# A change to a kernel

A Trainium2 kernel in Tile for eight cores. Each change is traced through the code before it is run; then its result is given, and at the end why.

## The inputs

From the reference program:

~~~python
kernel_name = 'mk_xattn_ffn_d1_seqx_r4_265f0b'
~~~

The reference program's inputs, by name, type and shape, before any split over the cores:

~~~text
x: bfloat16 [8, 112, 512]
ctx_512: bfloat16 [8, 375, 128]
L0_xattn_Wq: bfloat16 [512, 512]
L0_xattn_Wkv_expand: bfloat16 [1024, 128]
L0_xattn_Wout: bfloat16 [512, 512]
L0_ffn_gate_weight: bfloat16 [8, 512]
L0_ffn_gate_up_weights: bfloat16 [8, 704, 512]
L0_ffn_down_weights: bfloat16 [8, 512, 352]
L0_ffn_shared_gate_up: bfloat16 [1408, 512]
L0_ffn_shared_down: bfloat16 [512, 704]
~~~

## The kernel

This version passes the check below. Lines that stand in the diff are not repeated here, as marked.

~~~python
# ... lines 1 to 9 stand in the diff
L = 128
F = 352
E = 8
# ... lines 13 to 18 stand in the diff
SCALE = 1.0 / (32.0 ** 0.5)
EPS = 1e-5
GROUPS = [list(range(8))]
ALL = ("core_a", "core_b", "hbm")
def input_shard_spec():
    return {
        "x": (ALL, None, None),
        "ctx_512": (ALL, None, None),
        "L0_ffn_gate_up_weights": (ALL, None, None),
        "L0_ffn_down_weights": (ALL, None, None),
        "L0_ffn_shared_gate_up": (ALL, None),
        "L0_ffn_shared_down": (None, ALL),
    }
def kernel(tc, ins, outs):
    nc = tc.nc
    out = outs[0]
    with tc.sbuf_pool(name="sb", bufs=1) as sb, tc.psum_pool(name="ps", bufs=1) as ps:
        _body(tc, nc, ins, out, sb, ps)
def _body(tc, nc, ins, out, sb, ps):
    V, S, G, PE = nc.vector, nc.scalar, nc.gpsimd, nc.tensor
    def bank(dt=F32, name="bk"):
        return ps.tile([128, 512 if dt == F32 else 1024], dt, name=name, tag="bank", bufs=7)
    def cast(eng, o, i):
        if eng == "v":
# ... lines 43 to 342 stand in the diff
            for g in range(2):
# ... lines 344 to 359 stand in the diff
            for f in range(3):
# ... lines 361 to 378 stand in the diff
~~~

## The check

Each version is built for the chip and then run in the instruction-level simulator with its race detector on. The run must end, and the outputs must be finite and agree with the reference within bounds. A version can fail by a data race, a semaphore race, a deadlock, NaN or inf, wrong values, a read of memory that it has not written, or a refusal by the build. The simulator fills memory that was never written with NaN and refuses most reads of bytes that still belong to an earlier tile. Tile gives a tile its slot at its first write; tiles of one tag take their slots in the order in which the code first writes them, while other ready work may be reordered; a deadlock over slots is found when the kernel is built. The race detector takes semaphore waits and drains, with what follows from them, as order. Queue order serves between TensorE's matmuls and transposes, except in the row-tile case below; on another engine it does not order a compute instruction's write after an earlier compute instruction's read, whatever the distance. It also counts as data races, when nothing orders them, two engines on one PSUM bank and 32-partition quadrant, reads included; two matmuls from different row tiles of one tiling mode into one bank and quadrant; and two Pool instructions in which different Q7 cores both read or both write the same 16 partitions, the cores being counted from each operand's start partition. A wait on an engine's compute instruction covers its earlier compute instructions. Most reads of SBUF or PSUM bytes last written under another tensor's name are refused, padding included.

## Change 1, to the kernel above

~~~diff
--- before.py
+++ after.py
@@ -1,9 +1,11 @@
 from concourse import mybir, bass
 BF = mybir.dt.bfloat16
 F32 = mybir.dt.float32
+I32 = mybir.dt.int32
 ACTF = mybir.ActivationFunctionType
 ALU = mybir.AluOpType
 AX = mybir.AxisListType
+ET = mybir.EngineType
 T = 112
 H = 512
 NH = 16
@@ -13,6 +15,9 @@
 SL = 14
 NT = 4
 CAP = SL * NT
+HS = CAP // 2
+NS = E * HS
+PAY = 4 * CAP + 2
 FT = (128, 128, 96)
 FO = (0, 128, 256)
 NEG = -1e30
@@ -43,300 +48,46 @@
             V.tensor_copy(o, i)
         else:
             S.copy(o, i)
-    x = sb.tile([T, H], BF, name="x")
-    nc.sync.dma_start(out=x[:], in_=ins["x"][0])
-    ctx = sb.tile([T, L], BF, name="ctx")
-    nc.scalar.dma_start(out=ctx[:], in_=ins["ctx_512"][0, 0:T, :])
-    wkv = sb.tile([128, 8, L], BF, name="wkv")
-    nc.scalar.dma_start(out=wkv[:], in_=ins["L0_xattn_Wkv_expand"].rearrange("(a p) l -> p a l", p=128))
-    wq = sb.tile([128, 4, H], BF, name="wq")
-    nc.sync.dma_start(out=wq[:], in_=ins["L0_xattn_Wq"].rearrange("(a p) l -> p a l", p=128))
-    gw = sb.tile([E, H], BF, name="gw")
-    nc.scalar.dma_start(out=gw[:], in_=ins["L0_ffn_gate_weight"][:, :])
-    wo = sb.tile([128, 4, H], BF, name="wo")
-    nc.sync.dma_start(out=wo[:], in_=ins["L0_xattn_Wout"].rearrange("(a p) l -> p a l", p=128))
-    sgu = sb.tile([88, 2, H], BF, name="sgu")
-    nc.sync.dma_start(out=sgu[:], in_=ins["L0_ffn_shared_gate_up"].rearrange("(a p) l -> p a l", p=88))
-    sdn = sb.tile([128, 4, 88], BF, name="sdn")
-    nc.sync.dma_start(out=sdn[:], in_=ins["L0_ffn_shared_down"].rearrange("(a p) l -> p a l", p=128))
-    wgu = sb.tile([128, 2, 3, H], BF, name="wgu")
-    gu_in = ins["L0_ffn_gate_up_weights"][0].rearrange("(g f) h -> g f h", g=2)
-    for g in range(2):
-        nc.sync.dma_start(out=wgu[:, g, 0:2, :], in_=gu_in[g, 0:256, :].rearrange("(t p) h -> p t h", p=128))
-        nc.sync.dma_start(out=wgu[0:96, g, 2, :], in_=gu_in[g, 256:352, :])
-    wdn = sb.tile([128, 4, F], BF, name="wdn")
-    nc.sync.dma_start(out=wdn[:], in_=ins["L0_ffn_down_weights"][0].rearrange("(a p) l -> p a l", p=128))
-    S.preload_act_table_set("natural_log_exp_and_others")
-    epst = sb.tile([128, 1], F32, name="epst")
-    G.memset(epst[:], EPS)
-    ident = sb.tile([128, 128], BF, name="ident")
-    G.memset(ident[:], 1.0)
-    G.affine_select(out=ident[:], in_=ident[:], pattern=[[-1, 128]], compare_op=ALU.is_equal,
-                    fill=0.0, base=0, channel_multiplier=1)
-    mS = sb.tile([T, T], BF, name="mS")
-    G.memset(mS[:], 0.0)
-    G.affine_select(out=mS[:], in_=mS[:], pattern=[[-1, T]], compare_op=ALU.is_ge,
-                    fill=NEG, base=0, channel_multiplier=1)
-    mT = sb.tile([T, T], BF, name="mT")
-    G.memset(mT[:], 0.0)
-    G.affine_select(out=mT[:], in_=mT[:], pattern=[[1, T]], compare_op=ALU.is_ge,
-                    fill=NEG, base=0, channel_multiplier=-1)
-    ones = sb.tile([128, 32], BF, name="ones")
-    G.memset(ones[:], 1.0)
-    up = sb.tile([T, T], BF, name="up")
-    G.memset(up[:], 1.0)
-    G.affine_select(out=up[:], in_=up[:], pattern=[[1, T]], compare_op=ALU.is_gt,
-                    fill=0.0, base=0, channel_multiplier=-1)
-    iot = sb.tile([T, CAP], BF, name="iot")
-    G.iota(iot[:], pattern=[[1, CAP]], base=-128, channel_multiplier=0, allow_small_or_imprecise_dtypes=True)
-    shw = sb.tile([128, 1216], BF, name="shw")
-    G.memset(shw[:, 704:1216], 0.0)
-    def norm_stats(src, nm):
-        st = sb.tile([T, 6], F32, name=nm + "st")
-        V.bn_stats(st[:], src)
-        mv = sb.tile([T, 2], F32, name=nm + "mv")
-        V.bn_aggr(mv[:], st[:])
-        rs = sb.tile([T, 1], F32, name=nm + "rs")
-        ln = sb.tile([T, 1], F32, name=nm + "ln")
-        S.activation(ln[:], mv[:, 1:2], ACTF.Ln, bias=epst[0:T, :])
-        S.activation(rs[:], ln[:], ACTF.Exp, scale=-0.5)
-        return mv, rs
-    mv1, rs1 = norm_stats(x[:], "l1")
-    xn = sb.tile([T, H], BF, name="xn")
-    V.tensor_scalar(xn[:], x[:], mv1[:, 0:1], rs1[:], ALU.subtract, ALU.mult)
-    tb = bank(BF, "tb")
-    PE.transpose(tb[:, 0:T], ctx[:], ident[0:T, 0:T])
-    ctxT = sb.tile([L, T], BF, name="ctxT")
-    cast("v", ctxT[:], tb[:, 0:T])
-    tkv = bank(BF, "tkv")
-    for a in range(8):
-        PE.transpose(tkv[:, a * 128:(a + 1) * 128], wkv[:, a, :], ident[:])
-    wkvT = sb.tile([L, 1024], BF, name="wkvT")
-    cast("s", wkvT[:, 0:512], tkv[:, 0:512])
-    cast("s", wkvT[:, 512:1024], tkv[:, 512:1024])
-    kps = bank(name="kps")
-    for c in range(4):
-        PE.matmul(kps[:, c * T:(c + 1) * T], lhsT=wkvT[:, c * 128:(c + 1) * 128], rhs=ctxT[:], start=True, stop=True)
-    kT = sb.tile([128, 4, T], BF, name="kT")
-    cast("s", kT[:].rearrange("p a b -> p (a b)"), kps[:, 0:4 * T])
-    vps = bank(name="vps")
-    PE.matmul(vps[0:T, :], lhsT=ctxT[:], rhs=wkvT[:, 512:1024], start=True, stop=True)
-    vv = sb.tile([T, H], BF, name="vv")
-    cast("s", vv[:], vps[0:T, :])
-    txn = bank(BF, "txn")
-    for k in range(4):
-        PE.transpose(txn[:, k * T:(k + 1) * T], xn[:, k * 128:(k + 1) * 128], ident[0:T, 0:T])
-    xnT = sb.tile([128, 4, T], BF, name="xnT")
-    cast("v", xnT[:].rearrange("p a b -> p (a b)"), txn[:, 0:4 * T])
-    wqT = sb.tile([128, 4, H], BF, name="wqT")
-    for kk in range(2):
-        tw = bank(BF, "tw")
-        for j in range(2):
-            for a in range(4):
-                PE.transpose(tw[:, j * 512 + a * 128: j * 512 + (a + 1) * 128],
-                             wq[:, a, (2 * kk + j) * 128:(2 * kk + j + 1) * 128], ident[:])
-        cast("v", wqT[:, 2 * kk, :], tw[:, 0:512])
-        cast("s", wqT[:, 2 * kk + 1, :], tw[:, 512:1024])
-    qps = bank(name="qps")
-    for c in range(4):
-        for k in range(4):
-            PE.matmul(qps[:, c * T:(c + 1) * T], lhsT=wqT[:, k, c * 128:(c + 1) * 128], rhs=xnT[:, k, :],
-                      start=(k == 0), stop=(k == 3))
-    qT = sb.tile([128, 4, T], BF, name="qT")
-    cast("v", qT[:].rearrange("p a b -> p (a b)"), qps[:, 0:4 * T])
-    mSb = mS[:].unsqueeze(1).to_broadcast([T, 4, T])
-    mTb = mT[:].unsqueeze(1).to_broadcast([T, 4, T])
-    nm = sb.tile([T, 4, 4], BF, name="nm")
-    for j in range(4):
-        s = bank(name="s")
-        sv = s[0:T, 0:4 * T].rearrange("p (a b) -> p a b", a=4)
-        PE.matmul(sv, lhsT=ident[0:T, 0:T], rhs=mSb, start=True, stop=False)
-        for c in range(4):
-            PE.matmul(sv[:, c, :], lhsT=qT[32 * j:32 * j + 32, c, :], rhs=kT[32 * j:32 * j + 32, c, :],
-                      start=False, stop=(c == 3))
-        V.tensor_reduce(nm[:, j, :], sv, axis=AX.X, op=ALU.max, negate=True)
-    pT = sb.tile([T, 4, 4, T], BF, name="pT")
-    for j in range(4):
-        s = bank(name="st")
-        sv = s[0:T, 0:4 * T].rearrange("p (a b) -> p a b", a=4)
-        PE.matmul(sv, lhsT=ident[0:T, 0:T], rhs=mTb, start=True, stop=False)
-        for c in range(4):
-            PE.matmul(sv[:, c, :], lhsT=kT[32 * j:32 * j + 32, c, :], rhs=qT[32 * j:32 * j + 32, c, :],
-                      start=False, stop=False)
-        for c in range(4):
-            PE.matmul(sv[:, c, :], lhsT=nm[:, j, c:c + 1].to_broadcast([T, T]), rhs=ident[0:T, 0:T],
-                      start=False, stop=(c == 3))
-        S.activation(pT[:, j, :, :], sv, ACTF.Exp, scale=SCALE)
-    dps = bank(name="dps")
-    ops_ = bank(name="ops")
-    for j in range(4):
-        PE.matmul(dps[32 * j:32 * j + 32, 0:4 * T], lhsT=ones[0:T, :], rhs=pT[:, j, :, :].rearrange("p a b -> p (a b)"),
-                  start=True, stop=True)
-    for c in range(4):
-        for j in range(4):
-            h = 4 * c + j
-            PE.matmul(ops_[32 * j:32 * j + 32, c * T:(c + 1) * T], lhsT=vv[:, 32 * h:32 * h + 32],
-                      rhs=pT[:, j, c, :], start=True, stop=True)
-    rd = sb.tile([128, 4 * T], F32, name="rd")
-    oT = sb.tile([128, 4, T], BF, name="oT")
-    V.reciprocal(rd[:], dps[:, 0:4 * T])
-    V.tensor_tensor(oT[:].rearrange("p a b -> p (a b)"), rd[:], ops_[:, 0:4 * T], ALU.mult)
-    woT = sb.tile([128, 4, H], BF, name="woT")
-    for kk in range(2):
-        tw = bank(BF, "two")
-        for j in range(2):
-            for a in range(4):
-                PE.transpose(tw[:, j * 512 + a * 128: j * 512 + (a + 1) * 128],
-                             wo[:, a, (2 * kk + j) * 128:(2 * kk + j + 1) * 128], ident[:])
-        cast("s", woT[:, 2 * kk, :], tw[:, 0:512])
-        cast("v", woT[:, 2 * kk + 1, :], tw[:, 512:1024])
-    tx = bank(BF, "tx")
-    for k in range(4):
-        PE.transpose(tx[:, k * T:(k + 1) * T], x[:, k * 128:(k + 1) * 128], ident[0:T, 0:T])
-    xT = sb.tile([128, 4, T], BF, name="xT")
-    cast("s", xT[:].rearrange("p a b -> p (a b)"), tx[:, 0:4 * T])
-    gst = sb.tile([E, 6], F32, name="gst")
-    V.bn_stats(gst[:], gw[:])
-    gmv = sb.tile([E, 2], F32, name="gmv")
-    V.bn_aggr(gmv[:], gst[:])
-    gcf = sb.tile([E, H], F32, name="gcf")
-    V.tensor_scalar(gcf[:], gw[:], gmv[:, 0:1], None, ALU.subtract)
-    ghl = sb.tile([E, 2, H], BF, name="ghl")
-    V.tensor_copy(ghl[:, 0, :], gcf[:])
-    V.tensor_tensor(ghl[:, 1, :], gcf[:], ghl[:, 0, :], ALU.subtract)
-    tg = bank(BF, "tg")
-    for k in range(4):
-        for i in range(2):
-            PE.transpose(tg[:, k * 16 + i * 8: k * 16 + i * 8 + 8], ghl[:, i, k * 128:(k + 1) * 128], ident[0:E, 0:E])
-    gT = sb.tile([128, 4, 2, E], BF, name="gT")
-    cast("v", gT[:].rearrange("p a b c -> p (a b c)"), tg[:, 0:64])
-    gwo_ps = bank(name="gwo_ps")
-    for m in range(4):
-        for a in range(4):
-            for i in range(2):
-                PE.matmul(gwo_ps[:, m * 8:m * 8 + 8], lhsT=wo[:, a, m * 128:(m + 1) * 128], rhs=gT[:, a, i, :],
-                          start=(a == 0 and i == 0), stop=(a == 3 and i == 1))
-    gwo = sb.tile([128, 4, E], BF, name="gwo")
-    cast("v", gwo[:].rearrange("p a b -> p (a b)"), gwo_ps[:, 0:32])
-    lps = bank(name="lps")
-    for k in range(4):
-        for i in range(2):
-            PE.matmul(lps[0:T, 0:8], lhsT=xT[:, k, :], rhs=gT[:, k, i, :], start=(k == 0 and i == 0), stop=False)
-    for c in range(4):
-        PE.matmul(lps[0:T, 0:8], lhsT=oT[:, c, :], rhs=gwo[:, c, :], start=False, stop=(c == 3))
-    x1 = ps.tile([128, 512], F32, name="x1")
-    PE.matmul(x1[0:T, :], lhsT=ident[0:T, 0:T], rhs=x[:], start=True, stop=False)
-    for c in range(4):
-        PE.matmul(x1[0:T, :], lhsT=oT[:, c, :], rhs=woT[:, c, :], start=False, stop=(c == 3))
-    lg = sb.tile([T, E], F32, name="lg")
-    V.tensor_copy(lg[:], lps[0:T, 0:8])
-    m8 = sb.tile([T, E], F32, name="m8")
-    V.max(m8[:], lg[:])
-    mask = sb.tile([T, E], BF, name="mask")
-    V.tensor_scalar(mask[:], lg[:], m8[:, 1:2], None, ALU.is_ge)
-    pps = bank(name="pps")
-    PE.matmul(pps[0:T, 0:8], lhsT=up[:], rhs=mask[:], start=True, stop=True)
-    mv2, rs2 = norm_stats(x1[0:T, :], "l2")
-    xn2 = sb.tile([T, H], BF, name="xn2")
-    nmr = sb.tile([T, 1], F32, name="nmr")
-    V.tensor_scalar(nmr[:], mv2[:, 0:1], rs2[:], -1.0, ALU.mult, ALU.mult)
-    S.activation(xn2[:, 0:256], x1[0:T, 0:256], ACTF.Identity, bias=nmr[:], scale=rs2[:])
-    posm = sb.tile([T, E], BF, name="posm")
-    V.scalar_tensor_tensor(posm[:], mask[:], -128.0, pps[0:T, 0:8], ALU.mult, ALU.add)
-    pm = sb.tile([T, E, CAP], BF, name="pm")
-    V.tensor_tensor(pm[:], iot[:].unsqueeze(1).to_broadcast([T, E, CAP]),
-                    posm[:].unsqueeze(2).to_broadcast([T, E, CAP]), ALU.is_equal)
-    S.activation(xn2[:, 256:512], x1[0:T, 256:512], ACTF.Identity, bias=nmr[:], scale=rs2[:])
-    snd = sb.tile([128, E, 4, CAP], BF, name="snd")
-    for k in range(4):
-        d = bank(name="d")
-        PE.matmul(d[:, 0:E * CAP], lhsT=xn2[:, k * 128:(k + 1) * 128], rhs=pm[:].rearrange("p a b -> p (a b)"),
-                  start=True, stop=True)
-        cast("sv"[k % 2], snd[:, :, k, :], d[:, 0:E * CAP].rearrange("p (a b) -> p a b", a=E))
-    rcv = sb.tile([128, E, 4, CAP], BF, name="rcv")
+    def flat(ap):
+        return ap.rearrange("p a b -> p (a b)")
+    rcv = sb.tile([128, E, PAY], BF, name="rcv")
     yr = sb.tile([T, NT, H], BF, name="yr")
     shT = sb.tile([128, 8, 1216], BF, name="shT")
-    ts = bank(BF, "ts")
-    for k in range(4):
-        for r in range(2):
-            PE.transpose(ts[:, k * 176 + r * 88: k * 176 + r * 88 + 88], sgu[:, r, k * 128:(k + 1) * 128],
-                         ident[0:88, 0:88])
-    cast("s", shw[:, 0:704], ts[:, 0:704])
-    ts2 = bank(BF, "ts2")
-    for a in range(4):
-        PE.transpose(ts2[0:88, a * 128:(a + 1) * 128], sdn[:, a, :], ident[:])
-    V.tensor_scalar(shw[0:88, 704:1216], ts2[0:88, 0:512], 0.5, None, ALU.mult)
-    with tc.collective(replica_groups=GROUPS, shared_outs=[shT[:]], sems=1) as cc:
-        inc = cc.remote_dma_broadcast_einops(shT[:], shw[:], remote_sem=cc.sems[0], repeat="R p f -> S p R f")
-        cc.wait_inc(cc.sems[0], inc, acquire=[shT[:]])
+    res = sb.tile([T, H], BF, name="res")
+    gat = sb.tile([T, 2, 8, H // 2], BF, name="gat")
+    xn2 = sb.tile([T, H], BF, name="xn2")
+    mask = sb.tile([T, E], BF, name="mask")
+    posm = sb.tile([T, E], BF, name="posm")
+    comb = sb.tile([T, E], BF, name="comb")
+    x1 = ps.tile([128, 512], F32, name="x1")
+    fli = sb.tile([1, 1], I32, name="fli")
     wguT = sb.tile([128, 4, 2, F], BF, name="wguT")
-    for k in range(4):
-        tw = bank(BF, "twg")
-        for g in range(2):
-            for t in range(3):
-                PE.transpose(tw[:, g * F + FO[t]: g * F + FO[t] + FT[t]], wgu[0:FT[t], g, t, k * 128:(k + 1) * 128],
-                             ident[0:FT[t], 0:FT[t]])
-        cast("sv"[k % 2], wguT[:, k, :, :].rearrange("p a b -> p (a b)"), tw[:, 0:2 * F])
     wdT = sb.tile([128, 3, H], BF, name="wdT")
-    for t in range(3):
-        tw = bank(BF, "twd")
-        for a in range(4):
-            PE.transpose(tw[0:FT[t], a * 128:(a + 1) * 128], wdn[:, a, FO[t]:FO[t] + FT[t]], ident[:])
-        if t == 1:
-            V.tensor_scalar(wdT[0:FT[t], t, :], tw[0:FT[t], 0:512], 0.5, None, ALU.mult)
-        else:
-            S.mul(wdT[0:FT[t], t, :], tw[0:FT[t], 0:512], 0.5)
-    with tc.collective(replica_groups=GROUPS, shared_outs=[rcv[:]], sems=1) as cc:
-        inc = cc.remote_dma_broadcast_einops(rcv[:], snd[:], remote_sem=cc.sems[0], rearrange="R p S k s -> S p R k s")
-        cc.wait_inc(cc.sems[0], inc, acquire=[rcv[:]])
-    nb = sb.tile([T, 1], F32, name="nb")
-    V.tensor_scalar(nb[:], m8[:, 0:1], rs2[:], -1.0, ALU.mult, ALU.mult)
-    ex = sb.tile([T, E], F32, name="ex")
-    sm = sb.tile([T, 1], F32, name="sm")
-    S.activation(ex[:], lg[:], ACTF.Exp, bias=nb[:], scale=rs2[:], accum_out=sm[:])
-    rsm = sb.tile([T, 1], F32, name="rsm")
-    V.reciprocal(rsm[:], sm[:])
-    comb = sb.tile([T, E], BF, name="comb")
-    V.scalar_tensor_tensor(comb[:], ex[:], rsm[:], mask[:], ALU.mult, ALU.mult)
-    pw = sb.tile([T, NT, E, SL], BF, name="pw")
-    V.tensor_tensor(pw[:].rearrange("p t e a -> p e t a"), pm[:].rearrange("p e (t a) -> p e t a", t=NT),
-                    comb[:].unsqueeze(2).unsqueeze(3).to_broadcast([T, E, NT, SL]), ALU.mult)
-    tp = bank(BF, "tp")
-    for t in range(NT):
-        PE.transpose(tp[0:T, t * T:(t + 1) * T], pw[:, t, :, :].rearrange("p e a -> p (e a)"), ident[0:T, 0:T])
-    pwT = sb.tile([T, NT, T], BF, name="pwT")
-    cast("s", pwT[:].rearrange("p a b -> p (a b)"), tp[0:T, 0:NT * T])
-    t2 = bank(BF, "t2")
-    for k in range(4):
-        PE.transpose(t2[:, k * T:(k + 1) * T], xn2[:, k * 128:(k + 1) * 128], ident[0:T, 0:T])
-    xn2T = sb.tile([128, 4, T], BF, name="xn2T")
-    cast("s", xn2T[:].rearrange("p a b -> p (a b)"), t2[:, 0:4 * T])
-    sact = sb.tile([88, 8, T], BF, name="sact")
-    for i2 in range(2):
-        gb = bank(name="sg")
-        ub = bank(name="su")
-        for i in range(4):
-            ii = 4 * i2 + i
-            for k in range(4):
-                o = k * 176 + 88 * (ii % 2)
-                PE.matmul(gb[0:88, i * T:(i + 1) * T], lhsT=shT[:, ii // 2, o:o + 88], rhs=xn2T[:, k, :],
-                          start=(k == 0), stop=(k == 3))
-            for k in range(4):
-                o = k * 176 + 88 * (ii % 2)
-                PE.matmul(ub[0:88, i * T:(i + 1) * T], lhsT=shT[:, 4 + ii // 2, o:o + 88], rhs=xn2T[:, k, :],
-                          start=(k == 0), stop=(k == 3))
-        th = sb.tile([88, 4 * T], F32, name="sth", bufs=2)
-        S.activation(th[:], gb[0:88, 0:4 * T], ACTF.Tanh, scale=0.5)
-        tm = sb.tile([88, 4 * T], F32, name="stm", bufs=2)
-        V.scalar_tensor_tensor(tm[:], th[:], 1.0, gb[0:88, 0:4 * T], ALU.add, ALU.mult)
-        V.tensor_tensor(sact[:, 4 * i2:4 * i2 + 4, :].rearrange("p a b -> p (a b)"), tm[:], ub[0:88, 0:4 * T], ALU.mult)
-    for i in range(8):
-        PE.matmul(x1[0:T, :], lhsT=sact[:, i, :], rhs=shT[0:88, i, 704:1216], start=False, stop=(i == 7),
-                  skip_group_check=True)
-    HS = CAP // 2
-    ysb = sb.tile([T, NT, H], BF, name="ysb")
-    NS = E * HS
-    for hf in range(2):
+    ident = sb.tile([128, 128], BF, name="ident")
+    iot = sb.tile([T, 2, CAP], BF, name="iot")
+    def slots(rd):
+        pm = sb.tile([T, E, CAP], BF, name="pm", tag="pm", bufs=1)
+        V.tensor_tensor(pm[:], iot[:, rd, :].unsqueeze(1).to_broadcast([T, E, CAP]),
+                        posm[:].unsqueeze(2).to_broadcast([T, E, CAP]), ALU.is_equal)
+        return pm
+    def fill(pm, snd):
+        for k in range(4):
+            d = bank(name="d")
+            PE.matmul(d[:, 0:E * CAP], lhsT=xn2[:, k * 128:(k + 1) * 128], rhs=flat(pm[:]), start=True, stop=True)
+            cast("sv"[k % 2], snd[:, :, k * CAP:(k + 1) * CAP],
+                 d[:, 0:E * CAP].rearrange("p (a b) -> p a b", a=E))
+    def slot_weights(pm):
+        pw = sb.tile([T, NT, E, SL], BF, name="pw", tag="pw", bufs=1)
+        V.tensor_tensor(pw[:].rearrange("p t e a -> p e t a"), pm[:].rearrange("p e (t a) -> p e t a", t=NT),
+                        comb[:].unsqueeze(2).unsqueeze(3).to_broadcast([T, E, NT, SL]), ALU.mult)
+        tp = bank(BF, "tp")
+        for t in range(NT):
+            PE.transpose(tp[0:T, t * T:(t + 1) * T], pw[:, t, :, :].rearrange("p e a -> p (e a)"), ident[0:T, 0:T])
+        pwT = sb.tile([T, NT, T], BF, name="pwT", tag="pwT", bufs=1)
+        cast("s", flat(pwT[:]), tp[0:T, 0:NT * T])
+        return pwT
+    def expert(hf, ysb):
+        rv = rcv[:, :, 0:4 * CAP].rearrange("p r (k s) -> p r k s", k=4)
         acts = []
         for f in range(3):
             gu = bank(name="gu")
@@ -344,16 +95,16 @@
                 for k in range(4):
                     PE.matmul(gu[0:FT[f], g * NS:(g + 1) * NS].rearrange("p (a b) -> p a b", a=E),
                               lhsT=wguT[:, k, g, FO[f]:FO[f] + FT[f]],
-                              rhs=rcv[:, :, k, hf * HS:(hf + 1) * HS], start=(k == 0), stop=(k == 3))
-            th = sb.tile([128, NS], F32, name="eth", bufs=3)
-            S.activation(th[0:FT[f], :], gu[0:FT[f], 0:NS], ACTF.Tanh, scale=0.5)
-            tm = sb.tile([128, NS], F32, name="etm", bufs=3)
-            V.scalar_tensor_tensor(tm[0:FT[f], :], th[0:FT[f], :], 1.0, gu[0:FT[f], 0:NS], ALU.add, ALU.mult)
-            ac = sb.tile([128, 2, E, SL], BF, name="eac", bufs=6)
+                              rhs=rv[:, :, k, hf * HS:(hf + 1) * HS], start=(k == 0), stop=(k == 3))
+            sg = sb.tile([128, NS], F32, name="esg", tag="esg", bufs=3)
+            S.activation(sg[0:FT[f], :], gu[0:FT[f], 0:NS], ACTF.Silu)
+            ac = sb.tile([128, 2, E, SL], BF, name="eac", tag="eac", bufs=6)
             V.tensor_tensor(ac[0:FT[f]].rearrange("p t r a -> p r t a"),
-                            tm[0:FT[f], :].rearrange("p (r t a) -> p r t a", r=E, t=2),
+                            sg[0:FT[f], :].rearrange("p (r t a) -> p r t a", r=E, t=2),
                             gu[0:FT[f], NS:2 * NS].rearrange("p (r t a) -> p r t a", r=E, t=2), ALU.mult)
             acts.append(ac)
+        return acts
+    def down(hf, acts, ysb):
         for t2_ in range(2):
             t = 2 * hf + t2_
             y = bank(name="y")
@@ -361,18 +112,375 @@
                 PE.matmul(y[0:T, :], lhsT=acts[f][0:FT[f], t2_, :, :].rearrange("p r a -> p (r a)"),
                           rhs=wdT[0:FT[f], f, :], start=(f == 0), stop=(f == 2))
             cast("sv"[t2_], ysb[:, t, :], y[0:T, :])
-        with tc.collective(replica_groups=GROUPS, shared_outs=[yr[:]], sems=1) as cc:
-            inc = cc.remote_dma_broadcast_einops(yr[:, 2 * hf:2 * hf + 2, :], ysb[:, 2 * hf:2 * hf + 2, :],
-                                                 remote_sem=cc.sems[0],
-                                                 rearrange="R (S a) t f -> S (R a) t f", sizes={"S": 8})
-            cc.wait_inc(cc.sems[0], inc, acquire=[yr[:, 2 * hf:2 * hf + 2, :]])
-    res = sb.tile([T, H], BF, name="res")
-    gat = sb.tile([T, 8, H], BF, name="gat")
-    for t in range(NT):
-        PE.matmul(x1[0:T, :], lhsT=pwT[:, t, :], rhs=yr[:, t, :], start=False, stop=(t == NT - 1), skip_group_check=True)
-    cast("s", res[:, 0:256], x1[0:T, 0:256])
-    cast("v", res[:, 256:512], x1[0:T, 256:512])
-    with tc.collective(replica_groups=GROUPS, shared_outs=[gat[:]], sems=1) as cc:
-        inc = cc.remote_dma_broadcast_einops(gat[:], res[:], remote_sem=cc.sems[0], repeat="R p f -> S p R f")
-        cc.wait_inc(cc.sems[0], inc, acquire=[gat[:]])
-    nc.sync.dma_start(out=out[:].rearrange("b t h -> t b h"), in_=gat[:])
+    def send_y(cc, sem, hf, ysb):
+        inc = cc.remote_dma_broadcast_einops(yr[:, 2 * hf:2 * hf + 2, :], ysb[:, 2 * hf:2 * hf + 2, :],
+                                             remote_sem=sem, rearrange="R (S a) t f -> S (R a) t f", sizes={"S": 8})
+        cc.wait_inc(sem, inc, acquire=[yr[:, 2 * hf:2 * hf + 2, :]])
+    def combine(pwT, t, lo, hi, last):
+        PE.matmul(x1[0:T, lo:hi], lhsT=pwT[:, t, :], rhs=yr[:, t, lo:hi], start=False, stop=last,
+                  skip_group_check=True)
+    def gather(cc, sem, hf):
+        inc = cc.remote_dma_broadcast_einops(gat[:, hf], res[:, hf * 256:(hf + 1) * 256], remote_sem=sem,
+                                             repeat="R p f -> S p R f")
+        cc.wait_inc(sem, inc, acquire=[gat[:, hf]])
+    def store(hf):
+        nc.sync.dma_start(out=out[:, :, hf * 256:(hf + 1) * 256].rearrange("b t h -> t b h"), in_=gat[:, hf])
+    with tc.manual_schedule(engines={ET.PE, ET.Activation, ET.DVE, ET.SP}):
+        x = sb.tile([T, H], BF, name="x")
+        nc.sync.dma_start(out=x[:], in_=ins["x"][0])
+        ctx = sb.tile([T, L], BF, name="ctx")
+        nc.sync.dma_start(out=ctx[:], in_=ins["ctx_512"][0, 0:T, :])
+        wkv = sb.tile([128, 4, 2, L], BF, name="wkv")
+        nc.sync.dma_start(out=wkv[:], in_=ins["L0_xattn_Wkv_expand"].rearrange("(a p b) l -> p a b l", p=128, b=2))
+        wq = sb.tile([128, 4, H], BF, name="wq")
+        nc.sync.dma_start(out=wq[:], in_=ins["L0_xattn_Wq"].rearrange("(a p) l -> p a l", p=128))
+        sgu = sb.tile([88, 2, H], BF, name="sgu")
+        nc.sync.dma_start(out=sgu[:], in_=ins["L0_ffn_shared_gate_up"].rearrange("(a p) l -> p a l", p=88))
+        sdn = sb.tile([128, 4, 88], BF, name="sdn")
+        nc.sync.dma_start(out=sdn[:], in_=ins["L0_ffn_shared_down"].rearrange("(p a) l -> p a l", a=4))
+        gw = sb.tile([E, H], BF, name="gw")
+        nc.sync.dma_start(out=gw[:], in_=ins["L0_ffn_gate_weight"][:, :])
+        wo = sb.tile([128, 4, H], BF, name="wo")
+        nc.sync.dma_start(out=wo[:], in_=ins["L0_xattn_Wout"].rearrange("(a p) l -> p a l", p=128))
+        wgu = sb.tile([128, 2, 3, H], BF, name="wgu")
+        gu_in = ins["L0_ffn_gate_up_weights"][0].rearrange("(g f) h -> g f h", g=2)
+        for g in range(2):
+            nc.sync.dma_start(out=wgu[:, g, 0:2, :], in_=gu_in[g, 0:256, :].rearrange("(t p) h -> p t h", p=128))
+        nc.sync.dma_start(out=wgu[0:96, :, 2, :], in_=gu_in[:, 256:352, :].rearrange("g p h -> p g h"))
+        wdn = sb.tile([128, 4, F], BF, name="wdn")
+        nc.sync.dma_start(out=wdn[:], in_=ins["L0_ffn_down_weights"][0].rearrange("(a p) l -> p a l", p=128))
+        S.preload_act_table_set("natural_log_exp_and_others")
+        G.memset(ident[:], 1.0)
+        G.affine_select(out=ident[:], in_=ident[:], pattern=[[-1, 128]], compare_op=ALU.is_equal,
+                        fill=0.0, base=0, channel_multiplier=1)
+        epst = sb.tile([128, 1], F32, name="epst")
+        G.memset(epst[:], EPS)
+        mS = sb.tile([T, T], BF, name="mS")
+        G.memset(mS[:], 0.0)
+        G.affine_select(out=mS[:], in_=mS[:], pattern=[[-1, T]], compare_op=ALU.is_ge,
+                        fill=NEG, base=0, channel_multiplier=1)
+        vv = sb.tile([T, NH, 33], BF, name="vv")
+        G.memset(vv[:, :, 32:33], 1.0)
+        mT = sb.tile([T, T], BF, name="mT")
+        G.memset(mT[:], 0.0)
+        G.affine_select(out=mT[:], in_=mT[:], pattern=[[1, T]], compare_op=ALU.is_ge,
+                        fill=NEG, base=0, channel_multiplier=-1)
+        shw = sb.tile([128, 1216], BF, name="shw")
+        G.memset(shw[:, 704:1216], 0.0)
+        ones = sb.tile([T, 128], BF, name="ones")
+        G.memset(ones[:], 1.0)
+        up = sb.tile([T, T], BF, name="up")
+        G.memset(up[:], 1.0)
+        G.affine_select(out=up[:], in_=up[:], pattern=[[1, T]], compare_op=ALU.is_gt,
+                        fill=0.0, base=0, channel_multiplier=-1)
+        for rd in range(2):
+            G.iota(iot[:, rd, :], pattern=[[1, CAP]], base=-128 + rd * CAP, channel_multiplier=0,
+                   allow_small_or_imprecise_dtypes=True)
+        snd = sb.tile([128, E, PAY], BF, name="snd")
+        G.memset(snd[:, :, 4 * CAP:PAY], 0.0)
+        for i in range(7):
+            PE.matmul(x1[:, :].rearrange("p (a b) -> p a b", a=4), lhsT=ident[:],
+                      rhs=ident[:].unsqueeze(1).to_broadcast([128, 4, 128]), start=True, stop=True)
+        st1 = sb.tile([T, 6], F32, name="st1")
+        V.bn_stats(st1[:], x[:])
+        mv1 = sb.tile([T, 2], F32, name="mv1")
+        V.bn_aggr(mv1[:], st1[:])
+        ln1 = sb.tile([T, 1], F32, name="ln1")
+        S.activation(ln1[:], mv1[:, 1:2], ACTF.Ln, bias=epst[0:T, :])
+        rs1 = sb.tile([T, 1], F32, name="rs1")
+        S.activation(rs1[:], ln1[:], ACTF.Exp, scale=-0.5)
+        tx = bank(BF, "tx")
+        for k in range(4):
+            PE.transpose(tx[:, k * T:(k + 1) * T], x[:, k * 128:(k + 1) * 128], ident[0:T, 0:T])
+        tb = bank(BF, "tb")
+        PE.transpose(tb[:, 0:T], ctx[:], ident[0:T, 0:T])
+        ctxT = sb.tile([L, T], BF, name="ctxT")
+        cast("v", ctxT[:], tb[:, 0:T])
+        xn = sb.tile([T, H], BF, name="xn")
+        V.tensor_scalar(xn[:], x[:], mv1[:, 0:1], rs1[:], ALU.subtract, ALU.mult)
+        xT = sb.tile([128, 4, T], BF, name="xT")
+        cast("s", flat(xT[:]), tx[:, 0:4 * T])
+        tkv = bank(BF, "tkv")
+        for a in range(4):
+            for b in range(2):
+                PE.transpose(tkv[:, (2 * a + b) * 128:(2 * a + b + 1) * 128], wkv[:, a, b, :], ident[:])
+        wkvT = sb.tile([L, 4, 2, 128], BF, name="wkvT")
+        cast("s", wkvT[:, 0:2].rearrange("l a b p -> l (a b p)"), tkv[:, 0:512])
+        cast("v", wkvT[:, 2:4].rearrange("l a b p -> l (a b p)"), tkv[:, 512:1024])
+        txn = bank(BF, "txn")
+        for k in range(4):
+            PE.transpose(txn[:, k * T:(k + 1) * T], xn[:, k * 128:(k + 1) * 128], ident[0:T, 0:T])
+        xnT = sb.tile([128, 4, T], BF, name="xnT")
+        cast("v", flat(xnT[:]), txn[:, 0:4 * T])
+        kps = bank(name="kps")
+        for c in range(4):
+            PE.matmul(kps[:, c * T:(c + 1) * T],
+                      lhsT=wkvT[:, c // 2, :, 64 * (c % 2):64 * (c % 2) + 64].rearrange("l b p -> l p b"),
+                      rhs=ctxT[:], start=True, stop=True)
+        kT = sb.tile([128, 4, T], BF, name="kT")
+        cast("s", flat(kT[:]), kps[:, 0:4 * T])
+        vps = bank(name="vps")
+        PE.matmul(vps[0:T, :].rearrange("t (a p b) -> t a p b", a=2, p=128), lhsT=ctxT[:],
+                  rhs=wkvT[:, 2:4].rearrange("l a b p -> l a p b"), start=True, stop=True)
+        cast("v", vv[:, :, 0:32], vps[0:T, :].rearrange("t (h d) -> t h d", h=NH))
+        wqT = sb.tile([128, 4, H], BF, name="wqT")
+        for kk in range(2):
+            tw = bank(BF, "tw")
+            for j in range(2):
+                for a in range(4):
+                    PE.transpose(tw[:, j * 512 + a * 128: j * 512 + (a + 1) * 128],
+                                 wq[:, a, (2 * kk + j) * 128:(2 * kk + j + 1) * 128], ident[:])
+                cast("vs"[j], wqT[:, 2 * kk + j, :], tw[:, j * 512:(j + 1) * 512])
+        qps = bank(name="qps")
+        for c in range(4):
+            for k in range(4):
+                PE.matmul(qps[:, c * T:(c + 1) * T], lhsT=wqT[:, k, c * 128:(c + 1) * 128], rhs=xnT[:, k, :],
+                          start=(k == 0), stop=(k == 3))
+        qT = sb.tile([128, 4, T], BF, name="qT")
+        cast("v", flat(qT[:]), qps[:, 0:4 * T])
+        ts = bank(BF, "ts")
+        for k in range(4):
+            for r in range(2):
+                PE.transpose(ts[:, k * 176 + r * 88: k * 176 + r * 88 + 88], sgu[:, r, k * 128:(k + 1) * 128],
+                             ident[0:88, 0:88])
+        cast("s", shw[:, 0:704], ts[:, 0:704])
+        ts2 = bank(BF, "ts2")
+        for a in range(4):
+            PE.transpose(ts2[0:88, a * 128:(a + 1) * 128], sdn[:, a, :], ident[:])
+        cast("s", shw[0:88, 704:1216], ts2[0:88, 0:512])
+        gj = sb.tile([E, H], F32, name="gj")
+        gm = sb.tile([E, 1], F32, name="gm")
+        S.activation(gj[:], gw[:], ACTF.Identity, scale=1.0 / H, accum_out=gm[:])
+        gcf = sb.tile([E, H], F32, name="gcf")
+        G.tensor_scalar(gcf[:], gw[:], gm[:], None, ALU.subtract)
+        ghl = sb.tile([E, 2, H], BF, name="ghl")
+        G.tensor_copy(ghl[:, 0, :], gcf[:])
+        G.tensor_tensor(ghl[:, 1, :], gcf[:], ghl[:, 0, :], ALU.subtract)
+        with tc.collective(replica_groups=GROUPS, shared_outs=[shT[:], rcv[:], yr[:], gat[:]], sems=6) as cc:
+            inc = cc.remote_dma_broadcast_einops(shT[:], shw[:], remote_sem=cc.sems[0], repeat="R p f -> S p R f")
+            cc.wait_inc(cc.sems[0], inc, acquire=[shT[:]])
+            mSb = mS[:].unsqueeze(1).to_broadcast([T, 4, T])
+            mTb = mT[:].unsqueeze(1).to_broadcast([T, 4, T])
+            nm = sb.tile([T, 4, 4], BF, name="nm")
+            sts = []
+            def smax(j):
+                s = bank(name="s")
+                sv = s[0:T, 0:4 * T].rearrange("p (a b) -> p a b", a=4)
+                PE.matmul(sv, lhsT=ident[0:T, 0:T], rhs=mSb, start=True, stop=False)
+                for c in range(4):
+                    PE.matmul(sv[:, c, :], lhsT=qT[32 * j:32 * j + 32, c, :], rhs=kT[32 * j:32 * j + 32, c, :],
+                              start=False, stop=(c == 3))
+                V.tensor_reduce(nm[:, j, :], sv, axis=AX.X, op=ALU.max, negate=True)
+            def strans(j):
+                s = bank(name="st")
+                sv = s[0:T, 0:4 * T].rearrange("p (a b) -> p a b", a=4)
+                PE.matmul(sv, lhsT=ident[0:T, 0:T], rhs=mTb, start=True, stop=False)
+                for c in range(4):
+                    PE.matmul(sv[:, c, :], lhsT=kT[32 * j:32 * j + 32, c, :], rhs=qT[32 * j:32 * j + 32, c, :],
+                              start=False, stop=False)
+                sts.append(sv)
+            pT = sb.tile([T, 4, 4, T], BF, name="pT")
+            def sexp(j):
+                sv = sts[j]
+                for c in range(4):
+                    PE.matmul(sv[:, c, :], lhsT=nm[:, j, c:c + 1].to_broadcast([T, T]), rhs=ident[0:T, 0:T],
+                              start=False, stop=(c == 3))
+                S.activation(pT[:, j, :, :], sv, ACTF.Exp, scale=SCALE)
+            wov = wo[:].rearrange("p a (c j d) -> p a j c d", c=4, j=4)
+            woT = sb.tile([128, 4, H], BF, name="woT")
+            twos = []
+            def wot(j):
+                if j % 2 == 0:
+                    twos.append(bank(BF, "two"))
+                for a in range(4):
+                    PE.transpose(twos[-1][:, (j % 2) * 512 + a * 128: (j % 2) * 512 + (a + 1) * 128],
+                                 wov[:, a, j], ident[:])
+            def woe(eng, j):
+                cast(eng, woT[:, j, :], twos[j // 2][:, (j % 2) * 512:(j % 2) * 512 + 512])
+            rd_ = sb.tile([T, 4, 4], F32, name="rd")
+            on = sb.tile([T, 4, 4, 32], BF, name="on")
+            oT = sb.tile([128, 4, T], BF, name="oT")
+            obs = []
+            tob = []
+            def av(j):
+                if j % 2 == 0:
+                    obs.append(bank(name="ob"))
+                ov = obs[-1][0:T, (j % 2) * 132:(j % 2) * 132 + 132].rearrange("q (c d) -> q c d", c=4)
+                for c in range(4):
+                    PE.matmul(ov[:, c, :], lhsT=pT[:, j, c, :], rhs=vv[:, 4 * c + j, :], start=True, stop=True)
+                V.reciprocal(rd_[:, j, :], ov[:, :, 32])
+                V.tensor_tensor(on[:, j], ov[:, :, 0:32], rd_[:, j, :].unsqueeze(2).to_broadcast([T, 4, 32]), ALU.mult)
+            def ot(j, eng):
+                if j == 0:
+                    tob.append(bank(BF, "tob"))
+                PE.transpose(tob[0][:, j * T:(j + 1) * T], on[:, j].rearrange("q c d -> q (c d)"), ident[0:T, 0:T])
+                cast(eng, oT[:, j, :], tob[0][:, j * T:(j + 1) * T])
+            smax(0)
+            smax(1)
+            strans(0)
+            smax(2)
+            sexp(0)
+            strans(1)
+            smax(3)
+            sexp(1)
+            wot(0)
+            woe("v", 0)
+            strans(2)
+            sexp(2)
+            av(0)
+            wot(1)
+            woe("v", 1)
+            strans(3)
+            sexp(3)
+            ot(0, "v")
+            av(1)
+            tg = bank(BF, "tg")
+            for k in range(4):
+                for i in range(2):
+                    PE.transpose(tg[:, k * 16 + i * 8: k * 16 + i * 8 + 8], ghl[:, i, k * 128:(k + 1) * 128],
+                                 ident[0:E, 0:E])
+            gT = sb.tile([128, 4, 2, E], BF, name="gT")
+            cast("v", gT[:].rearrange("p a b c -> p (a b c)"), tg[:, 0:64])
+            wot(2)
+            wot(3)
+            ot(1, "v")
+            av(2)
+            gwo_ps = bank(name="gwo_ps")
+            for m in range(4):
+                for a in range(4):
+                    for i in range(2):
+                        PE.matmul(gwo_ps[:, m * 8:m * 8 + 8], lhsT=wov[:, a, m], rhs=gT[:, a, i, :],
+                                  start=(a == 0 and i == 0), stop=(a == 3 and i == 1))
+            gwo = sb.tile([128, 4, E], BF, name="gwo")
+            ot(2, "v")
+            av(3)
+            cast("s", flat(gwo[:]), gwo_ps[:, 0:32])
+            woe("s", 2)
+            woe("s", 3)
+            ot(3, "v")
+            lps = bank(name="lps")
+            for k in range(4):
+                for i in range(2):
+                    PE.matmul(lps[0:T, 0:8], lhsT=xT[:, k, :], rhs=gT[:, k, i, :], start=(k == 0 and i == 0), stop=False)
+            PE.matmul(x1[0:T, :], lhsT=ident[0:T, 0:T], rhs=x[:], start=True, stop=False)
+            for j in range(3):
+                PE.matmul(lps[0:T, 0:8], lhsT=oT[:, j, :], rhs=gwo[:, j, :], start=False, stop=False)
+                PE.matmul(x1[0:T, :], lhsT=oT[:, j, :], rhs=woT[:, j, :], start=False, stop=False)
+            PE.matmul(lps[0:T, 0:8], lhsT=oT[:, 3, :], rhs=gwo[:, 3, :], start=False, stop=True)
+            st2 = sb.tile([T, 2, 6], F32, name="st2")
+            for hh in range(2):
+                PE.matmul(x1[0:T, hh * 256:(hh + 1) * 256], lhsT=oT[:, 3, :], rhs=woT[:, 3, hh * 256:(hh + 1) * 256],
+                          start=False, stop=(hh == 1))
+            lg = sb.tile([T, E], F32, name="lg")
+            cast("s", lg[:], lps[0:T, 0:8])
+            for hh in range(2):
+                V.bn_stats(st2[:, hh, :], x1[0:T, hh * 256:(hh + 1) * 256])
+            mv2 = sb.tile([T, 2], F32, name="mv2")
+            V.bn_aggr(mv2[:], st2[:])
+            ln2 = sb.tile([T, 1], F32, name="ln2")
+            S.activation(ln2[:], mv2[:, 1:2], ACTF.Ln, bias=epst[0:T, :])
+            rs2 = sb.tile([T, 1], F32, name="rs2")
+            S.activation(rs2[:], ln2[:], ACTF.Exp, scale=-0.5)
+            m8 = sb.tile([T, E], F32, name="m8")
+            V.max(m8[:], lg[:])
+            V.tensor_scalar(mask[:], lg[:], m8[:, 1:2], None, ALU.is_ge)
+            pps = bank(name="pps")
+            PE.matmul(pps[0:T, 0:8], lhsT=up[:], rhs=mask[:], start=True, stop=True)
+            PE.matmul(pps[:, 8:16], lhsT=ones[:], rhs=mask[:], start=True, stop=True)
+            V.scalar_tensor_tensor(posm[:], mask[:], -128.0, pps[0:T, 0:8], ALU.mult, ALU.add)
+            V.tensor_scalar(xn2[:, 0:256], x1[0:T, 0:256], mv2[:, 0:1], rs2[:], ALU.subtract, ALU.mult)
+            nmr = sb.tile([T, 1], F32, name="nmr")
+            nmu = sb.tile([T, 1], F32, name="nmu")
+            pm = slots(0)
+            V.tensor_scalar(xn2[:, 256:512], x1[0:T, 256:512], mv2[:, 0:1], rs2[:], ALU.subtract, ALU.mult)
+            for k in range(4):
+                tw = bank(BF, "twg")
+                for g in range(2):
+                    for t in range(3):
+                        PE.transpose(tw[:, g * F + FO[t]: g * F + FO[t] + FT[t]],
+                                     wgu[0:FT[t], g, t, k * 128:(k + 1) * 128], ident[0:FT[t], 0:FT[t]])
+                cast("s", wguT[:, k, :, :].rearrange("p a b -> p (a b)"), tw[:, 0:2 * F])
+            cnt = sb.tile([128, 1], F32, name="cnt")
+            V.tensor_reduce(cnt[:], pps[:, 8:16], axis=AX.X, op=ALU.max)
+            V.tensor_copy(snd[:, :, 4 * CAP:4 * CAP + 1], cnt[:].unsqueeze(1).to_broadcast([128, E, 1]))
+            fill(pm, snd)
+            inc = cc.remote_dma_broadcast_einops(rcv[:], snd[:], remote_sem=cc.sems[1], rearrange="R p S f -> S p R f")
+            cc.wait_inc(cc.sems[1], inc, acquire=[rcv[:]])
+            nb = sb.tile([T, 1], F32, name="nb")
+            V.tensor_scalar(nb[:], m8[:, 0:1], rs2[:], -1.0, ALU.mult, ALU.mult)
+            ex = sb.tile([T, E], F32, name="ex")
+            sm = sb.tile([T, 1], F32, name="sm")
+            S.activation(ex[:], lg[:], ACTF.Exp, bias=nb[:], scale=rs2[:], accum_out=sm[:])
+            S.preload_act_table_set("silu_and_others")
+            t2 = bank(BF, "t2")
+            for k in range(4):
+                PE.transpose(t2[:, k * T:(k + 1) * T], xn2[:, k * 128:(k + 1) * 128], ident[0:T, 0:T])
+            xn2T = sb.tile([128, 4, T], BF, name="xn2T")
+            cast("v", flat(xn2T[:]), t2[:, 0:4 * T])
+            rsm = sb.tile([T, 1], F32, name="rsm")
+            V.reciprocal(rsm[:], sm[:])
+            V.scalar_tensor_tensor(comb[:], ex[:], rsm[:], mask[:], ALU.mult, ALU.mult)
+            for t in range(3):
+                tw = bank(BF, "twd")
+                for a in range(4):
+                    PE.transpose(tw[0:FT[t], a * 128:(a + 1) * 128], wdn[:, a, FO[t]:FO[t] + FT[t]], ident[:])
+                cast("v", wdT[0:FT[t], t, :], tw[0:FT[t], 0:512])
+            sact = sb.tile([88, 8, T], BF, name="sact")
+            for i2 in range(2):
+                gb = bank(name="sg")
+                ub = bank(name="su")
+                for i in range(4):
+                    ii = 4 * i2 + i
+                    for b, s0 in ((gb, 0), (ub, 4)):
+                        for k in range(4):
+                            o = k * 176 + 88 * (ii % 2)
+                            PE.matmul(b[0:88, i * T:(i + 1) * T], lhsT=shT[:, s0 + ii // 2, o:o + 88], rhs=xn2T[:, k, :],
+                                      start=(k == 0), stop=(k == 3))
+                sg = sb.tile([88, 4 * T], F32, name="ssg", bufs=2)
+                S.activation(sg[:], gb[0:88, 0:4 * T], ACTF.Silu)
+                V.tensor_tensor(flat(sact[:, 4 * i2:4 * i2 + 4, :]), sg[:], ub[0:88, 0:4 * T], ALU.mult)
+            pwT = slot_weights(pm)
+            ysb = sb.tile([T, NT, H], BF, name="ysb")
+            a0 = expert(0, ysb)
+            down(0, a0, ysb)
+            send_y(cc, cc.sems[2], 0, ysb)
+            a1 = expert(1, ysb)
+            down(1, a1, ysb)
+            send_y(cc, cc.sems[3], 1, ysb)
+            V.tensor_reduce(fli[:], rcv[0:1, :, 4 * CAP:4 * CAP + 1], axis=AX.XY, op=ALU.max)
+            for i in range(8):
+                PE.matmul(x1[0:T, :].rearrange("t (p a) -> t p a", a=4), lhsT=sact[:, i, :],
+                          rhs=shT[0:88, i, 704:1216].rearrange("f (a p) -> f p a", a=4), start=False, stop=False,
+                          skip_group_check=True)
+            for t in range(2):
+                combine(pwT, t, 0, H, False)
+            for hh in range(2):
+                for t in range(2, NT):
+                    combine(pwT, t, hh * 256, hh * 256 + 256, t == NT - 1)
+                cast("sv"[hh], res[:, hh * 256:(hh + 1) * 256], x1[0:T, hh * 256:(hh + 1) * 256])
+                gather(cc, cc.sems[4 + hh], hh)
+                store(hh)
+    flag = nc.values_load(fli[0:1, 0:1], min_val=0, max_val=T)
+    with tc.If(flag > CAP):
+        pm2 = slots(1)
+        snd2 = sb.tile([128, E, PAY], BF, name="snd2")
+        G.memset(snd2[:, :, 4 * CAP:PAY], 0.0)
+        fill(pm2, snd2)
+        pwT2 = slot_weights(pm2)
+        ysb2 = sb.tile([T, NT, H], BF, name="ysb2")
+        with tc.collective(replica_groups=GROUPS, shared_outs=[rcv[:], yr[:], gat[:]], sems=4) as c2:
+            inc = c2.remote_dma_broadcast_einops(rcv[:], snd2[:], remote_sem=c2.sems[0], rearrange="R p S f -> S p R f")
+            c2.wait_inc(c2.sems[0], inc, acquire=[rcv[:]])
+            for hf in range(2):
+                down(hf, expert(hf, ysb2), ysb2)
+                send_y(c2, c2.sems[1 + hf], hf, ysb2)
+            for t in range(NT):
+                combine(pwT2, t, 0, H, t == NT - 1)
+            cast("s", res[:], x1[0:T, :])
+            inc = 0
+            for hf in range(2):
+                inc += c2.remote_dma_broadcast_einops(gat[:, hf], res[:, hf * 256:(hf + 1) * 256],
+                                                      remote_sem=c2.sems[3], repeat="R p f -> S p R f")
+            c2.wait_inc(c2.sems[3], inc, acquire=[gat[:]])
+        for hf in range(2):
+            store(hf)
~~~

### Trace

1. The diff, hunk by hunk.
   - Constants: adds `I32`, `ET`, `HS`=28, `NS`=224, `PAY`=226.
   - First body hunk: the flat code becomes helpers (`slots`, `fill`, `slot_weights`, the start of `expert`); `down`, `send_y`, `combine`, `gather`, `store` follow in the later hunks. `rcv` becomes [128,8,226], `gat` [112,2,8,256], `iot` [112,2,56].
   - Expert hunk: tanh gating becomes `ACTF.Silu`; tags `esg` (3 slots) and `eac` (6).
   - Last hunk: `manual_schedule` over PE, Activation, DVE and SP; new layouts of `wkv`, `sdn`, `vv`, `woT`, `oT`; one collective with 6 semaphores; the flag `fli`; a `tc.If(flag > CAP)` block with a second collective.

2. `wkv` is loaded as `(a p b)`, so row = 256a+2p+b. Do the k chunks keep their rows? Chunk c uses `wkvT[:, c // 2, :, 64 * (c % 2):...]` viewed `l p b`. For c=0: a=0, p 0..63, rows 0..127. For c=1: p 64..127, rows 128..255. For c=3: a=1, rows 384..511. V uses a=2,3 in order `a p b`, rows 512..1023, written to columns in that order. The layouts agree.

3. Heads: h=4c+j. `av(j)` multiplies pT[k,j,c,q] by `vv[:, 4 * c + j, :]`, 33 columns, the last being the ones of `G.memset(vv[:, :, 32:33], 1.0)`. Column 32 is therefore the softmax denominator, which `V.reciprocal(rd_[:, j, :], ov[:, :, 32])` reads. `on[:, j]` flattens to row c*32+d, channel (4c+j)*32+d. `wov` is `p a j c d`, so `wov[:, a, j]` has the same row order, and both `woT[:, j]` and `gwo` pair with `oT[:, j]`. Values are kept.

4. `sdn` is `(p a)`: row 4p+a. `ts2` puts it at column a*128+p; the final matmul writes x1 as `(p a)` with rhs `f p a` from `(a p)`. Column 4p+a again. The 0.5 factors on `shw` and `wdT` vanish along with tanh: silu(g) = 0.5·g·(1+tanh(g/2)). Both sides of that change are present, for shared and routed experts.

5. Accumulation flags. The Trainium skill's PSUM page says a `first_mm` clears bits over the bank and written quadrants, leaving data. `x1`: seven warm-up matmuls with start=True, then the identity matmul with start=True on 112 rows, then only start=False through residual, shared experts and `combine`. Reads in between do not touch bits. `pps` takes two single matmuls; the second clears bits but not columns 0:8. `ob` pairs four groups per j, each a single matmul. `gwo_ps` groups finish one after another. In `s` and `st`, the four K=32 matmuls of one j lie in one row tile, and the others there have K=112, a different mode. Nothing is lost.

6. Could two engines meet in one bank? `tob` takes transposes for j=1 while DVE evacuates j=0; likewise `ob`, and x1 where `cast("s", res[:, 0:256], ...)` reads while PE would go on to columns 256:512. These share bank and quadrant, but all are Tile instructions on one tile and get same-bank dependencies; `manual_schedule` shows no lines that give up its semaphores.

7. Slots: 7 for `bank` plus x1 makes 8 banks. With code order kept on PE, does an allocation need a tile whose last reader comes later? First writes run s0, s1, st0, s2, st1, s3, two0, st2, ob0, st3, tob, tg, two1, ob1, gwo_ps, lps. At st1, s0, s1 and st0 have readers already issued. At st3, two0 is finished by `woe("v", 1)`. At `gwo_ps`, only tob, two1 and ob1 remain, four with itself. Later pps stays live across four `twg`, five tiles at most; `d`, `twd`, `sg`/`su`, `gu`, `y` are read promptly. `eac` holds 3 per half, 6 slots. `pm` with one slot: `pm2` is first written after `slot_weights(pm)` read it. No cycle.

8. Unwritten bytes. `snd`: `fill` covers 0:224, `V.tensor_copy(... 4 * CAP:4 * CAP + 1 ...)` column 224, the Pool memset column 225. So all 226 sent are written under `snd`. `shw`: 0:704 on all 128 rows by the cast; 704:1216 by memset then rows 0:88. `twg` columns 0:704 are full: 352 twice. `ysb` gets t=0..3, each half before its `send_y`. `nmr` and `nmu` are neither written nor read.

9. Communication. Semaphores 0..5 serve one transfer each, and each has one `wait_inc` with its acquired buffer. Is a buffer sent into while being used? `rcv`, `yr`, and `gat` are each received once in this collective (halves disjoint), after a joint entry through `shared_outs`. `gather(0)` reads res 0:256 while DVE writes 256:512, disjoint bytes. Each send order is the same on every core, so no core waits on a later send of another.

10. Does each core agree on the branch? `pps[:, 8:16]` holds counts per expert on all 128 rows, `cnt` their max, at most 112 and exact in bf16. Each rank receives every rank's value, and `fli` takes the max of all eight, so the flag is equal everywhere. A core cannot enter the second collective alone. If entered, `iot[:, 1]` starts at -72, covering positions 56..111, and x1 accumulates on top of set bits. `gat` and `out` are rewritten after the first stores, under Tile's tracking.

11. Legality. Pool ops (`tensor_scalar`, `tensor_copy`, `tensor_tensor` on `gcf`/`ghl`) touch SBUF only, partitions 0..7, so one Q7 core owns them. Matmul outputs stay within 512 fp32 columns. No VectorE op takes two PSUM tensor inputs: the shared and expert multiplications take `sg` from SBUF. Stationary views such as `wov[:, a, j]` step in free dims only. Exp and Ln come before the Silu set is loaded, and none follows it. How the builder treats a collective inside `tc.If` is not printed.

12. Weighing: no step leads to a certain fault. The riskiest accesses are the second-round reuse of `rcv`, `yr` and `gat` inside `tc.If`, closed by the common flag and the new collective's `shared_outs=[rcv[:], yr[:], gat[:]]`, and slot order under the manual schedule, closed in step 7. The forecast is that the version passes, with leftover risk in the builder's rules for the conditional collective.

Verdict before the run: it passes the check (chance of passing: 73 in 100).

### Result

The version was refused by the build.

~~~text
AssertionError: matmul: the stationary operand (lhsT) lowers to [[1024, 128], [1, 64], [128, 2]], which must be a [K, M] pattern with exactly one free dimension (got 3 dims including the partition dim); slice or rearrange lhsT so its free dims merge (the compiler back end: "RHS AP can only have one free dimension")
~~~

## Trying a fix

The message refuses a stationary operand with three dims: 128 partitions at step 1024, 64 elements at step 1, 2 at step 128. That is the `kps` operand: `wkvT` holds 4*2*128 = 1024 elements per row, a slice takes 64 of `p`, and `rearrange("l b p -> l p b")` puts `b`, of step 128, innermost. The two free dims cannot merge. The change's `(a p b)` load set this off; step 2 checked only row order. The repair can supply order `a p b` in memory. The casts out of `tkv` can write it, for both halves. Splitting the matmul by `b` would instead reorder the head channels in `kT`. The same slip stands in `wov[:, a, m]` and `wov[:, a, j]`, with 4 blocks at step 128 and 32 elements at step 1; a Pool copy of `wo` into that order mends both.

~~~diff
--- before.py
+++ after.py
@@ -205,7 +205,7 @@
             for b in range(2):
                 PE.transpose(tkv[:, (2 * a + b) * 128:(2 * a + b + 1) * 128], wkv[:, a, b, :], ident[:])
-        wkvT = sb.tile([L, 4, 2, 128], BF, name="wkvT")
-        cast("s", wkvT[:, 0:2].rearrange("l a b p -> l (a b p)"), tkv[:, 0:512])
-        cast("v", wkvT[:, 2:4].rearrange("l a b p -> l (a b p)"), tkv[:, 512:1024])
+        wkvT = sb.tile([L, 4, 128, 2], BF, name="wkvT")
+        cast("s", wkvT[:, 0:2], tkv[:, 0:512].rearrange("l (a b p) -> l a p b", a=2, b=2))
+        cast("v", wkvT[:, 2:4], tkv[:, 512:1024].rearrange("l (a b p) -> l a p b", a=2, b=2))
         txn = bank(BF, "txn")
         for k in range(4):
@@ -216,11 +216,11 @@
         for c in range(4):
             PE.matmul(kps[:, c * T:(c + 1) * T],
-                      lhsT=wkvT[:, c // 2, :, 64 * (c % 2):64 * (c % 2) + 64].rearrange("l b p -> l p b"),
+                      lhsT=wkvT[:, c // 2, 64 * (c % 2):64 * (c % 2) + 64, :].rearrange("l p b -> l (p b)"),
                       rhs=ctxT[:], start=True, stop=True)
         kT = sb.tile([128, 4, T], BF, name="kT")
         cast("s", flat(kT[:]), kps[:, 0:4 * T])
         vps = bank(name="vps")
-        PE.matmul(vps[0:T, :].rearrange("t (a p b) -> t a p b", a=2, p=128), lhsT=ctxT[:],
-                  rhs=wkvT[:, 2:4].rearrange("l a b p -> l a p b"), start=True, stop=True)
+        PE.matmul(vps[0:T, :], lhsT=ctxT[:],
+                  rhs=wkvT[:, 2:4].rearrange("l a p b -> l (a p b)"), start=True, stop=True)
         cast("v", vv[:, :, 0:32], vps[0:T, :].rearrange("t (h d) -> t h d", h=NH))
         wqT = sb.tile([128, 4, H], BF, name="wqT")
@@ -257,4 +257,8 @@
         G.tensor_copy(ghl[:, 0, :], gcf[:])
         G.tensor_tensor(ghl[:, 1, :], gcf[:], ghl[:, 0, :], ALU.subtract)
+        wov = sb.tile([128, 4, 4, 128], BF, name="wov")
+        for a in range(4):
+            G.tensor_copy(wov[:, a].rearrange("p j (c d) -> p j c d", c=4),
+                          wo[:, a, :].rearrange("p (c j d) -> p j c d", c=4, j=4))
         with tc.collective(replica_groups=GROUPS, shared_outs=[shT[:], rcv[:], yr[:], gat[:]], sems=6) as cc:
             inc = cc.remote_dma_broadcast_einops(shT[:], shw[:], remote_sem=cc.sems[0], repeat="R p f -> S p R f")
@@ -287,5 +291,4 @@
                               start=False, stop=(c == 3))
                 S.activation(pT[:, j, :, :], sv, ACTF.Exp, scale=SCALE)
-            wov = wo[:].rearrange("p a (c j d) -> p a j c d", c=4, j=4)
             woT = sb.tile([128, 4, H], BF, name="woT")
             twos = []
~~~

Every `wkvT` and `wov` operand now has one free dim of 128 or 512 elements in the same channel order, so the refusal should go. `wov` adds 4 KiB per partition and four Pool copies over SBUF only, whose operands start at partition 0, so each Q7 core keeps its own rows. No bank is added. The refusal came early in the build, so the later collective, the manual schedule and the conditional block are untested and hold most of the risk. Chance of passing: 58 in 100.

The patched version passed the check.

The run confirms that the patched version builds and passes the check; it was not run on a chip. The patch cures the fault: the operands themselves have one free dimension. It gives up the copy-free `wov` view, for four Pool copies and 4 KiB per partition, and the plain contiguous reads of `tkv`. The old `(a p)` load of `wkv` was another place to mend. No run tested the `wov` hunk alone, but by the message's rule the `gwo_ps` matmuls need it: there the old view was an `lhsT` with two free dims that do not merge.

## Why change 1 failed

The builder's rule, taken from the message, is that `lhsT` lowers to a [K, M] pattern with exactly one free dimension. Before the change the weights were loaded as `(a p)`, so `wkvT[:, c * 128:(c + 1) * 128]` was one run of 128. The `gwo_ps` matmuls and the `two` transposes likewise took plain 128-column slices of `wo`.

On a chip. The build refuses this version, so no program exists and nothing reaches a chip.

The trace in hindsight. Step 11 went wrong: "Stationary views such as `wov[:, a, j]` step in free dims only." It tested the partition dimension alone and assumed that any number of free dimensions suits `lhsT`. Step 2 had the failing view in hand and checked only which rows it names: "The layouts agree." That is right for values and says nothing of legality.

The printed shapes were enough to count the free dimensions of both views; the limit of one is the builder's, and the trace never asked for it.

Step 12 then placed the leftover risk in the conditional collective, which the message does not concern; the patched version passed with that block as the change wrote it.

To carry over. When a change re-lays out weights and feeds a sliced or rearranged view as `lhsT`, write its [step, count] pairs from the tile's shape and check that the free dims merge into one. Multi-dim views on `rhs` in the passing version show that the moving operand is not held to this.
